# Phase-1 pipeline: layer-norm statistics on the vector engine split into two stages and rescheduled, with the token offset of the sync engine's loop computed once per group

A Trainium2 kernel in raw Bass, reviewed for correctness before it was run.

## The reference

~~~python
import numpy as np
import jax
import jax.numpy as jnp
def _softmax(x, axis=-1):
    return jax.nn.softmax(x, axis=axis)
def _gelu(x):
    return jax.nn.gelu(x, approximate=True)
def _silu(x):
    return jax.nn.silu(x)
def _sigmoid(x):
    return jax.nn.sigmoid(x)
def _layernorm(x, axis=-1, eps=1e-05):
    m = jnp.mean(x, axis=axis, keepdims=True)
    v = jnp.var(x, axis=axis, keepdims=True)
    return (x - m) / jnp.sqrt(v + eps)
def _scatter_add(tgt, idx, src, axis=0):
    return tgt.at[idx].add(src)
def _segment_sum(src, seg, n):
    return jax.ops.segment_sum(src, seg, n)
kernel_name = 'mk_adaln_d1_jaxref_r4_19d30b'
def setup_inputs(seed: int=0):
    np.random.seed(seed)
    _w = jnp.asarray
    def _L0_attn_setup():
        import jax, jax.numpy as jnp
        import numpy as np
        import math
        N_HEAD = 16
        HEAD_QKV = 256
        WM_DECAY_LENGTH = 512
        WM_DECAY_RATE = 1.0
        WM_ECHOIC = 16
        def decay_weight_matrix(n):
            dl = WM_DECAY_LENGTH - WM_ECHOIC + 1
            nums = jnp.linspace(0.0, 1.0, dl)
            decay_values = 1.0 - jnp.power(nums, 1.0 / (np.e * WM_DECAY_RATE))
            decay_values = jnp.concatenate([jnp.ones(WM_ECHOIC - 1), decay_values])
            decay_values = decay_values[:n]
            idx = jnp.arange(n)[:, None] - jnp.arange(n)[None, :]
            mat = decay_values[jnp.clip(idx, 0, n - 1)]
            return jnp.tril(mat).astype(jnp.float32)
        key = jax.random.key(seed)
        k1, k2, k3 = jax.random.split(key, 3)
        B, T, C = (2, 512, 256)
        x = jax.random.normal(k1, (B, T, C), dtype=jnp.float32)
        W_attn = jax.random.normal(k2, (C, 3 * HEAD_QKV), dtype=jnp.float32) * (1.0 / math.sqrt(C))
        W_proj = jax.random.normal(k3, (HEAD_QKV, C), dtype=jnp.float32) * (1.0 / math.sqrt(HEAD_QKV))
        return {'x': x, 'W_attn': W_attn, 'W_proj': W_proj}
    _L0_attn_in = _L0_attn_setup()
    def _L0_ffn_setup():
        import jax, jax.numpy as jnp
        import numpy as np
        ALPHA = 1.0
        key = jax.random.key(seed)
        ks = jax.random.split(key, 7)
        B, S, IN, OUT = (8, 2048, 256, 256)
        RANK, DDIM, UDIM = (4, 100, 50)
        return {'hidden_states': jax.random.normal(ks[0], (B, S, IN), dtype=jnp.float32), 'W': jax.random.normal(ks[1], (OUT, IN), dtype=jnp.float32) * 0.02, 'b': jax.random.normal(ks[2], (OUT,), dtype=jnp.float32) * 0.02, 'lora_down': jax.random.normal(ks[3], (RANK, DDIM), dtype=jnp.float32) * 0.1, 'lora_up': jax.random.normal(ks[4], (UDIM, RANK), dtype=jnp.float32) * 0.1, 'down_aux': jax.random.normal(ks[5], (DDIM, IN), dtype=jnp.float32) * 0.03, 'up_aux': jax.random.normal(ks[6], (OUT, UDIM), dtype=jnp.float32) * 0.03}
    _L0_ffn_in = _L0_ffn_setup()
    _L0_c = _w((lambda *s: np.random.randn(*s).astype(np.float32) * 0.05)(1, 256))
    _L0_wmod = _w((lambda *s: np.random.randn(*s).astype(np.float32) * 0.05)(256, 6 * 256) * 256 ** (-0.5))
    _d = {'L0_attn_x': _L0_attn_in['x'], 'L0_attn_W_attn': _L0_attn_in['W_attn'], 'L0_attn_W_proj': _L0_attn_in['W_proj'], 'L0_ffn_W': _L0_ffn_in['W'], 'L0_ffn_b': _L0_ffn_in['b'], 'L0_ffn_lora_down': _L0_ffn_in['lora_down'], 'L0_ffn_lora_up': _L0_ffn_in['lora_up'], 'L0_ffn_down_aux': _L0_ffn_in['down_aux'], 'L0_ffn_up_aux': _L0_ffn_in['up_aux'], 'L0_c': _L0_c, 'L0_wmod': _L0_wmod}
    _x0 = _d['L0_attn_x']
    _d['L0_attn_x'] = jax.random.normal(jax.random.fold_in(jax.random.key(seed), 1), (1, 4096, 256), dtype=_x0.dtype)
    del _x0
    return _d
def reference(L0_attn_x, L0_attn_W_attn, L0_attn_W_proj, L0_ffn_W, L0_ffn_b, L0_ffn_lora_down, L0_ffn_lora_up, L0_ffn_down_aux, L0_ffn_up_aux, L0_c, L0_wmod):
    def _L0_attn_ref(x, W_attn, W_proj):
        import jax, jax.numpy as jnp
        import numpy as np
        import math
        N_HEAD = 16
        HEAD_QKV = 256
        WM_DECAY_LENGTH = 512
        WM_DECAY_RATE = 1.0
        WM_ECHOIC = 16
        def decay_weight_matrix(n):
            dl = WM_DECAY_LENGTH - WM_ECHOIC + 1
            nums = jnp.linspace(0.0, 1.0, dl)
            decay_values = 1.0 - jnp.power(nums, 1.0 / (np.e * WM_DECAY_RATE))
            decay_values = jnp.concatenate([jnp.ones(WM_ECHOIC - 1), decay_values])
            decay_values = decay_values[:n]
            idx = jnp.arange(n)[:, None] - jnp.arange(n)[None, :]
            mat = decay_values[jnp.clip(idx, 0, n - 1)]
            return jnp.tril(mat).astype(jnp.float32)
        B, T, C = x.shape
        hd = HEAD_QKV // N_HEAD
        qkv = x @ W_attn
        q, k, v = jnp.split(qkv, 3, axis=-1)
        q = q.reshape(B, T, N_HEAD, hd).transpose(0, 2, 1, 3)
        k = k.reshape(B, T, N_HEAD, hd).transpose(0, 2, 1, 3)
        v = v.reshape(B, T, N_HEAD, hd).transpose(0, 2, 1, 3)
        att = jnp.einsum('bhqd,bhkd->bhqk', q, k) * (1.0 / math.sqrt(hd))
        causal = jnp.tril(jnp.ones((T, T), dtype=bool))
        att = jnp.where(causal, att, -jnp.inf)
        att = jax.nn.softmax(att, axis=-1)
        att = att * decay_weight_matrix(T)
        y = jnp.einsum('bhqk,bhkd->bhqd', att, v)
        y = y.transpose(0, 2, 1, 3).reshape(B, T, HEAD_QKV)
        return y @ W_proj
    def _L0_ffn_ref(hidden_states, W, b, lora_down, lora_up, down_aux, up_aux):
        import jax, jax.numpy as jnp
        import numpy as np
        ALPHA = 1.0
        lilora_weight = up_aux @ (lora_up @ (lora_down @ down_aux))
        base = jnp.einsum('bsi,oi->bso', hidden_states, W) + b
        delta = jnp.einsum('bsi,oi->bso', hidden_states, lilora_weight)
        return base + ALPHA * delta
    x = L0_attn_x
    mod = (_silu(L0_c) @ L0_wmod).reshape(L0_c.shape[0], 6, 1, -1)
    sa, ca, ga, sb, cb, gb = (mod[:, 0], mod[:, 1], mod[:, 2], mod[:, 3], mod[:, 4], mod[:, 5])
    ga = (2 * (ga >= 0) - 1) * jnp.maximum(jnp.abs(ga), 0.25)
    gb = (2 * (gb >= 0) - 1) * jnp.maximum(jnp.abs(gb), 0.25)
    h = _layernorm(x, axis=-1) * (1 + ca) + sa
    x = x + ga * _L0_attn_ref(h, L0_attn_W_attn, L0_attn_W_proj)
    h = _layernorm(x, axis=-1) * (1 + cb) + sb
    x = x + gb * _L0_ffn_ref(h, L0_ffn_W, L0_ffn_b, L0_ffn_lora_down, L0_ffn_lora_up, L0_ffn_down_aux, L0_ffn_up_aux)
    return x
_drawn_inputs = setup_inputs
def setup_inputs(seed=0):
    import zlib
    import numpy as np
    out = dict(_drawn_inputs(seed))
    spreads = {}
    factors = {'L0_attn_W_attn': 4.512,
     'L0_attn_W_proj': 4.462,
     'L0_ffn_b': 200.0,
     'L0_ffn_lora_down': 8.0,
     'L0_ffn_lora_up': 8.0,
     'L0_ffn_down_aux': 8.0,
     'L0_ffn_up_aux': 8.0,
     'L0_ffn_W': 8.0}
    for name, (base, spread) in spreads.items():
        noise = np.random.default_rng([zlib.crc32(name.encode()), seed]).standard_normal(out[name].shape)
        drawn = base * np.exp(spread * noise) if base else spread * noise
        out[name] = jnp.asarray(drawn.astype(out[name].dtype))
    for name, factor in factors.items():
        out[name] = (out[name] * factor).astype(out[name].dtype)
    return out
~~~

## The kernel before

This version passed the check below.

Parts that the change does not touch are left out, as marked.

~~~python
import concourse.bass as bass
from concourse import mybir
from contextlib import ExitStack
def kernel_body(nc, x, w_attn, w_proj, ffn_wT, ffn_b, lora_downT, lora_upT, down_aux, up_auxT,
                            cond_cols, w_mod, ident_in, causal_in, decay_rows, decay_cols, out):
    fp32 = mybir.dt.float32
    bf16 = mybir.dt.bfloat16
    ALU = mybir.AluOpType
    ACT = mybir.ActivationFunctionType
    AX_X = mybir.AxisListType.X
    P = 128
    T, C = x.shape
    CH = C // P
    NT = T // P
    NH, HD = 16, 16
    PARTS = 3
    PAIRS = [(0, 0), (0, 1), (0, 2), (1, 0), (1, 1), (2, 0)]
    SROWS = len(PAIRS) * HD
    G = 4
    GT = G * P
    NG = NT // G
    EPS = 1e-5
    BANK = 512
    CW = 2 * BANK
    RING = 3
    WIN = 5
    VR = 8
    SCORE_SCALE = -0.25
# ... lines 29 to 35 left out
    def jobs(i):
        nb = blocks(i)
        return [(0, min(3, nb))] + ([(3, nb)] if nb > 3 else [])
    NCMAX = chunks(NT - 1)
    first_multi = min(i for i in range(NT) if chunks(i) > 1)
# ... lines 41 to 43 left out
    BY_ACT = [False, True, False]
# ... lines 45 to 47 left out
    PER_TILE = {k: count_units(0, NH // 3, NH % 3, k) for k in (False, True)}
# ... lines 49 to 55 left out
    class Unit:
# ... lines 57 to 73 left out
        def groups_before_reuse(self):
            if isinstance(self.h, int) and self.h < 2:
                return self.i * GROUPS
            return self.q + (self.i * GROUPS + 1 + (self.s - 1) // 3)
        def all_jobs(self):
            return self.h * len(self.jobs) + alljobs_base[self.i]
        def back(self, lag):
            if isinstance(self.q, int):
                h = self.h - lag
                i = self.i
                if h < 0:
                    h, i = h + NH, i - 1
                return Unit(i, h // 3, h % 3) if i >= 0 else None
            s = self.s - lag
            return Unit(self.i, self.q + s // 3, s % 3)
    PEEL = 4
# ... lines 90 to 96 left out
    TLAG = 2
    GROUPS = 1 + (NH - 1) // 3
# ... lines 99 to 106 left out
    parts_d = nc.dram_tensor("parts_d", [PARTS, 2, C, T], bf16, kind="Internal").ap()
    v_d = nc.dram_tensor("v_d", [T, C], fp32, kind="Internal").ap()
    y_d = nc.dram_tensor("y_d", [T, C], fp32, kind="Internal").ap()
# ... lines 110 to 114 left out
    with ctx:
        def sb(name, shape, dt, scope=ctx):
            return scope.enter_context(nc.sbuf_tensor(name, shape, dt))
        def sem(name):
            return ctx.enter_context(nc.semaphore(name))
# ... lines 120 to 128 left out
        aux_loaded = sem("aux_loaded")
        x_loaded = [sem(f"x_loaded{b}") for b in range(2)]
        v_step = sem("v_step")
        a_step = sem("a_step")
        pe_step = sem("pe_step")
        stat6_done = sem("stat6_done")
        stats_ready = sem("stats_ready")
        std_ready = sem("std_ready")
        rstd_done = sem("rstd_done")
        xn_ready = sem("xn_ready")
        xnT_ready = sem("xnT_ready")
        hT_by_act = sem("hT_by_act")
        hT_by_dve = sem("hT_by_dve")
        kq_ready = sem("kq_ready")
        v_ready = sem("v_ready")
        kq_out = sem("kq_out")
        v_out = sem("v_out")
        high_ready = sem("high_ready")
        rest1_ready = sem("rest1_ready")
        mid_ready = sem("mid_ready")
        low_ready = sem("low_ready")
        parts_stored = [sem(f"parts_stored{b}") for b in range(2)]
        v_stored = [sem(f"v_stored{b}") for b in range(2)]
        k_loaded = sem("k_loaded")
        s1 = ExitStack()
        with s1:
            w0 = sb("w0", [P, 9 * CH * C], fp32, s1)
            wmod_t = w0[:, 0:6 * CH * C].rearrange("p (h n) -> p h n", h=CH)
            wa = w0[:, 6 * CH * C:].rearrange("p (h n) -> p h n", h=CH)
            wa_f = w0[:, 0:3 * CH * C].rearrange("p (h n) -> p h n", h=CH)
            hT_odd = w0[:, 3 * CH * C:3 * CH * C + CH * GT].rearrange("p (h t) -> p h t", h=CH)
            v_sb = w0[:, 6 * CH * C:6 * CH * C + G * C].rearrange("p (t c) -> p t c", t=G)
            ld_t = sb("ld_t", [100, 4], fp32, s1)
            lu_t = sb("lu_t", [4, 50], fp32, s1)
            da_t = sb("da_t", [100, C], fp32, s1)
            ua_t = sb("ua_t", [50, C], fp32, s1)
            b_row = sb("b_row", [1, C], fp32, s1)
            ones_t = sb("ones_t", [P, P], fp32, s1)
            cnd = sb("cnd", [P, CH], fp32, s1)
            sil = sb("sil", [P, CH], fp32, s1)
            tmp_c = sb("tmp_c", [P, CH], fp32, s1)
            kq32 = sb("kq32", [P, 2, 4, GT], fp32, s1)
            sil_bc = kq32[:, 0, 0, 0:CH * P].rearrange("p (h n) -> p h n", h=CH)
            sh_bc = kq32[:, 0, 1, 0:2 * CH * P].rearrange("p (a h n) -> p a h n", a=2, h=CH)
            mod_c = sb("mod_c", [P, 4, CH], fp32, s1)
            gates = sb("gates", [P, 2, C], fp32, s1)
            kq_bias = sb("kq_bias", [P, 4], fp32, s1)
            v_bias = sb("v_bias", [P, C], fp32, s1)
            a2_t = sb("a2_t", [4, C], fp32, s1)
            a3_t = sb("a3_t", [50, C], fp32, s1)
            xs = sb("xs", [P, 2, G, C], fp32, s1)
            xn = sb("xn", [P, G, C], fp32, s1)
            gsign = xn[:, 0:2, :]
            st6 = sb("st6", [P, G, 6], fp32, s1)
            mv = sb("mv", [P, 2, G, 2], fp32, s1)
            sd = sb("sd", [P, 2, G], fp32, s1)
            rsd = sb("rsd", [P, 2, G], fp32, s1)
            hT = [sb("hT", [P, CH, GT], fp32, s1)[:], hT_odd]
            part = [sb(f"part{n}", [P, 4, GT], bf16, s1) for n in range(PARTS)]
            pt_ps = s1.enter_context(nc.psum_tensor("pt_ps", [P, CH, GT], fp32))
            kq_ps = s1.enter_context(nc.psum_tensor("kq_ps", [P, 4, GT], fp32))
            v_ps = s1.enter_context(nc.psum_tensor("v_ps", [P, G, C], fp32))
            w_ps = kq_ps
            KQ_OFF = [C, C + P, 0, P]
            SHIFT_A, SCALE_A, SHIFT_B, SCALE_B = range(4)
            MOD_OF = [0, 1, 3, 4]
            wa_d = w_attn.rearrange("(h p) n -> p h n", p=P)
            PE_MOD, PE_BIAS, PE_A2, PE_A3, PE_LW, PE_FB = range(1, 7)
            V_EPS, V_SIL, V_SH, V_BIAS, V_A2, V_A3, V_WF, V_DONE = 2, 7, 13, 22, 27, 28, 30, 36
            block = s1.enter_context(nc.Block())
            @block.sync
            def _(sp):
                for dst, src in ((cnd[:], cond_cols), (wmod_t, w_mod.rearrange("(h p) n -> p h n", p=P)),
                                 (wa, wa_d), (ident[:], ident_in)):
                    sp.dma_start(dst, src).then_inc(w_loaded, 16)
                def load_x(g, b):
                    sp.dma_start(xs[:, b], x_tiles[:, bass.ds(g * G, G), :]).then_inc(x_loaded[b], 16)
                load_x(0, 0)
                load_x(1, 1)
                for dst, src in ((wp_g[:], w_proj.rearrange("(h p) n -> p h n", p=P)),
                                 (wf_g[:], ffn_wT.rearrange("(h p) n -> p h n", p=P)),
                                 (ld_t[:], lora_downT), (lu_t[:], lora_upT), (da_t[:], down_aux),
                                 (ua_t[:], up_auxT), (b_row[:], ffn_b), (causal[:], causal_in)):
                    sp.dma_start(dst, src).then_inc(aux_loaded, 16)
                def body(g, b, k, first, last):
                    if last >= 2:
                        sp.wait_ge(xn_ready, g + 1)
                        load_x(g + 2, b)
                    tok = bass.ds(g * GT, GT)
                    for n, ready in ((0, high_ready), (None, v_out), (1, mid_ready), (2, low_ready)):
                        sp.wait_ge(ready, g + 1)
                        if n is None:
                            sp.dma_start(v_tiles[:, bass.ds(g * G, G), :], v_sb).then_inc(v_stored[b], 16)
                            continue
                        for kq in range(2):
                            sp.dma_start(parts_d[n, kq].rearrange("(m p) t -> p m t", p=P)[:, :, tok],
                                         part[n][:, 2 * kq:2 * kq + 2, :]).then_inc(parts_stored[b], 16)
                    sp.wait_ge(parts_stored[b], (k + 1) * 96)
                    for j, (_, kp) in enumerate(PAIRS):
                        sp.dma_start(k_stack[HD * j:HD * (j + 1), :, tok],
                                     parts_d[kp, 0, :, tok].rearrange("(h d) t -> d h t", d=HD)).then_inc(k_loaded, 16)
                paired(sp, NG, body)
                sp.wait_ge(k_loaded, 16 * len(PAIRS) * NG)
                for b in range(2):
                    sp.wait_ge(v_stored[b], 16 * (NG // 2))
            @block.scalar
            def _(act):
                act.wait_ge(w_loaded, 64)
                nc.scalar.activation(tmp_c[:], cnd[:], ACT.Exp, scale=-1.0).then_inc(a_step, 1)
                act.wait_ge(v_step, V_EPS)
                def std(g, b):
                    act.wait_ge(stats_ready, g + 1)
                    nc.scalar.activation(sd[:, b, :], mv[:, b, :, 1], ACT.Sqrt, bias=eps_t[:, 0:1]).then_inc(std_ready, 1)
                def half_hT(g, b):
                    act.wait_ge(xnT_ready, g + 1)
                    nc.scalar.copy(hT[b][:, 0, :], pt_ps[:, 0, :]).then_inc(hT_by_act, 1)
                std(0, 0)
                act.wait_ge(v_step, V_BIAS)
                half_hT(0, 0)
                std(1, 1)
                def body(g, b, k, first, last):
                    if first >= 2:
                        act.wait_ge(low_ready, g - 1)
                    elif first == 0:
                        act.wait_ge(v_step, V_DONE)
                    for m in range(4):
                        act.wait_ge(kq_ready, g * 4 + (m + 1))
                        nc.scalar.activation(kq32[:, b, m, :], kq_ps[:, m, :], ACT.Identity, bias=kq_bias[:, m:m + 1]
                                             ).then_inc(kq_out, 1)
                    if last >= 1:
                        if first >= 1:
                            act.wait_ge(v_ready, g)
                        half_hT(g + 1, 1 - b)
                    if first >= 1:
                        act.wait_ge(parts_stored[1 - b], (k + b) * 96)
                    act.wait_ge(kq_out, g * 4 + 4)
                    nc.scalar.copy(part[0][:], kq32[:, b]).then_inc(high_ready, 1)
                    if last >= 2:
                        std(g + 2, b)
                    act.wait_ge(rest1_ready, g + 1)
                    nc.scalar.copy(part[1][:], kq32[:, b]).then_inc(mid_ready, 1)
                paired(act, NG, body)
            @block.gpsimd
            def _(pool):
                def body(g, b, k, first, last):
                    pool.wait_ge(mid_ready, g + 1)
                    nc.gpsimd.tensor_tensor(part[2][:], kq32[:, b], part[1][:], ALU.subtract).then_inc(low_ready, 1)
                paired(pool, NG, body)
            steps = [0]
            @block.vector
            def _(dve):
                def step(ins):
                    steps[0] += 1
                    ins.then_inc(v_step, 1)
                    return steps[0]
                def serial(ins):
                    dve.wait_ge(v_step, step(ins))
                step(nc.vector.memset(ones_t[:], 1.0))
                serial(nc.vector.memset(eps_t[:], EPS))
                assert steps[0] == V_EPS
                dve.wait_ge(a_step, 1)
                serial(nc.vector.tensor_scalar_add(tmp_c[:], tmp_c[:], 1.0))
                serial(nc.vector.reciprocal(tmp_c[:], tmp_c[:]))
                serial(nc.vector.tensor_tensor(sil[:], cnd[:], tmp_c[:], ALU.mult))
                for cc in range(CH):
                    n = step(nc.vector.tensor_scalar(sil_bc[:, cc, :], ones_t[:], sil[:, cc:cc + 1], None, ALU.mult))
                assert n == V_SIL
                dve.wait_ge(pe_step, PE_MOD)
                serial(nc.vector.tensor_copy(mod_c[:], w_ps[:, 2, 0:8].rearrange("p (v h) -> p v h", h=CH)))
                g2 = gates[:].rearrange("p a c -> p (a c)")
                s2 = gsign.rearrange("p a c -> p (a c)")
                serial(nc.vector.tensor_copy(g2, w_ps[:, 0, :]))
                for a, v in ((0, SHIFT_A), (1, SHIFT_B)):
                    for cc in range(CH):
                        n = step(nc.vector.tensor_scalar(sh_bc[:, a, cc, :], ones_t[:], mod_c[:, v, cc:cc + 1], None, ALU.mult))
                assert n == V_SH
                for v in (SCALE_A, SCALE_B):
                    serial(nc.vector.tensor_scalar_add(mod_c[:, v, :], mod_c[:, v, :], 1.0))
                dve.wait_ge(pe_step, PE_BIAS)
                for cc in range(CH):
                    step(nc.vector.tensor_scalar(wa_f[:, cc, 0:C], wa[:, cc, 0:C], mod_c[:, SCALE_A, cc:cc + 1],
                                                 SCORE_SCALE, ALU.mult, ALU.mult))
                    step(nc.vector.tensor_scalar(wa_f[:, cc, C:3 * C], wa[:, cc, C:3 * C],
                                                 mod_c[:, SCALE_A, cc:cc + 1], None, ALU.mult))
                step(nc.vector.tensor_copy(kq_bias[:, 0:2], w_ps[:, 2, 0:2]))
                step(nc.vector.tensor_scalar(kq_bias[:, 2:4], w_ps[:, 2, 2:4], SCORE_SCALE, None, ALU.mult))
                serial(nc.vector.tensor_copy(v_bias[:], w_ps[:, 1, 0:C]))
                assert steps[0] == V_BIAS
                serial(nc.vector.tensor_scalar(s2, g2, 0.0, 2.0, ALU.is_ge, ALU.mult))
                serial(nc.vector.tensor_scalar_add(s2, s2, -1.0))
                serial(nc.vector.tensor_tensor(g2, g2, s2, ALU.mult))
                serial(nc.vector.scalar_tensor_tensor(g2, g2, 0.25, s2, ALU.max, ALU.mult))
                dve.wait_ge(pe_step, PE_A2)
                assert step(nc.vector.tensor_copy(a2_t[:], w_ps[0:4, 3, 0:C])) == V_A2
                dve.wait_ge(pe_step, PE_A3)
                assert step(nc.vector.tensor_copy(a3_t[:], w_ps[0:50, 3, 0:C])) == V_A3
                dve.wait_ge(pe_step, PE_LW)
                for cc in range(CH):
                    serial(nc.vector.tensor_tensor(wf_g[:, cc, :], wf_g[:, cc, :], w_ps[:, 3, C * cc:C * (cc + 1)], ALU.add))
                assert steps[0] == V_WF
                dve.wait_ge(aux_loaded, 128)
                dve.wait_ge(pe_step, PE_FB)
                for cc in range(CH):
                    step(nc.vector.tensor_tensor(wp_g[:, cc, :], wp_g[:, cc, :], gates[:, 0, :], ALU.mult))
                    step(nc.vector.scalar_tensor_tensor(wf_g[:, cc, :], wf_g[:, cc, :], mod_c[:, SCALE_B, cc:cc + 1],
                                                        gates[:, 1, :], ALU.mult, ALU.mult))
                step(nc.vector.tensor_tensor(f_bias[:], w_ps[:, 0, 0:C], gates[:, 1, :], ALU.mult))
                serial(nc.vector.tensor_copy(ident_b[:], ident[:]))
                assert steps[0] == V_DONE
                def stats(g, b, k):
                    dve.wait_ge(x_loaded[b], (k + 1) * 16)
                    for t in range(G):
                        last = nc.vector.bn_stats(st6[:, t, :], xs[:, b, t, :])
                    last.then_inc(stat6_done, 1)
                    dve.wait_ge(stat6_done, g + 1)
                    for t in range(G):
                        last = nc.vector.bn_aggr(mv[:, b, t, :], st6[:, t, :])
                    last.then_inc(stats_ready, 1)
                def normalise(g, b):
                    dve.wait_ge(std_ready, g + 1)
                    nc.vector.reciprocal(rsd[:, b, :], sd[:, b, :]).then_inc(rstd_done, 1)
                    dve.wait_ge(rstd_done, g + 1)
                    for t in range(G):
                        last = nc.vector.tensor_scalar(xn[:, t, :], xs[:, b, t, :], mv[:, b, t, 0:1],
                                                       rsd[:, b, t:t + 1], ALU.subtract, ALU.mult)
                    last.then_inc(xn_ready, 1)
                def half_hT(g, b):
                    dve.wait_ge(xnT_ready, g + 1)
                    nc.vector.tensor_copy(hT[b][:, 1, :], pt_ps[:, 1, :]).then_inc(hT_by_dve, 1)
                stats(0, 0, 0)
                dve.wait_ge(stats_ready, 1)
                normalise(0, 0)
                stats(1, 1, 0)
                half_hT(0, 0)
                def body(g, b, k, first, last):
                    if last >= 1:
                        dve.wait_ge(xnT_ready, g + 1)
                        dve.wait_ge(stats_ready, g + 2)
                        normalise(g + 1, 1 - b)
                    if last >= 2:
                        stats(g + 2, b, k + 1)
                    if last >= 1:
                        if first >= 1:
                            dve.wait_ge(v_ready, g)
                        half_hT(g + 1, 1 - b)
                    dve.wait_ge(high_ready, g + 1)
                    nc.vector.tensor_tensor(kq32[:, b], kq32[:, b], part[0][:], ALU.subtract).then_inc(rest1_ready, 1)
                    dve.wait_ge(v_ready, g + 1)
                    if first >= 1:
                        dve.wait_ge(v_stored[1 - b], (k + b) * 16)
                    nc.vector.tensor_tensor(v_sb, v_ps[:], v_bias[:].unsqueeze(1).to_broadcast([P, G, C]),
                                            ALU.add).then_inc(v_out, 1)
                paired(dve, NG, body)
            @block.tensor
            def _(pe):
                pe.wait_ge(w_loaded, 64)
                pe.wait_ge(v_step, V_SIL)
                for a, v in ((0, 2), (1, 5)):
                    for cc in range(CH):
                        nc.tensor.matmul(w_ps[:, 0, C * a:C * (a + 1)], sil_bc[:, cc, :], wmod_t[:, cc, C * v:C * (v + 1)],
                                         start=(cc == 0), stop=(cc == CH - 1))
                for a, v in enumerate(MOD_OF):
                    for hf in range(CH):
                        for cc in range(CH):
                            last = nc.tensor.matmul(w_ps[:, 2, 2 * a + hf:2 * a + hf + 1],
                                                    wmod_t[:, cc, C * v + P * hf:C * v + P * (hf + 1)],
                                                    sil[:, cc:cc + 1], start=(cc == 0), stop=(cc == CH - 1))
                last.then_inc(pe_step, 1)
                pe.wait_ge(v_step, V_SH)
                for m in range(4):
                    for cc in range(CH):
                        nc.tensor.matmul(w_ps[:, 2, m:m + 1], wa[:, cc, KQ_OFF[m]:KQ_OFF[m] + P],
                                         mod_c[:, SHIFT_A, cc:cc + 1], start=(cc == 0), stop=(cc == CH - 1))
                for cc in range(CH):
                    last = nc.tensor.matmul(w_ps[:, 1, 0:C], sh_bc[:, 0, cc, :], wa[:, cc, 2 * C:3 * C],
                                            start=(cc == 0), stop=(cc == CH - 1))
                last.then_inc(pe_step, 1)
                pe.wait_ge(aux_loaded, 128)
                nc.tensor.matmul(w_ps[0:4, 3, 0:C], ld_t[:], da_t[:], start=True, stop=True).then_inc(pe_step, 1)
                pe.wait_ge(v_step, V_A2)
                nc.tensor.matmul(w_ps[0:50, 3, 0:C], lu_t[:], a2_t[:], start=True, stop=True).then_inc(pe_step, 1)
                pe.wait_ge(v_step, V_A3)
                for cc in range(CH):
                    last = nc.tensor.matmul(w_ps[:, 3, C * cc:C * (cc + 1)], a3_t[:, P * cc:P * (cc + 1)], ua_t[:],
                                            start=True, stop=True)
                last.then_inc(pe_step, 1)
                pe.wait_ge(v_step, V_WF)
                for cc in range(CH):
                    nc.tensor.matmul(w_ps[:, 0, 0:C], sh_bc[:, 1, cc, :], wf_g[:, cc, :], start=(cc == 0), stop=False)
                nc.tensor.matmul(w_ps[:, 0, 0:C], ones_t[0:1, :], b_row[:], start=False, stop=True).then_inc(pe_step, 1)
                pe.wait_ge(v_step, V_DONE)
                def transposes(g):
                    pe.wait_ge(xn_ready, g + 1)
                    for t in range(G):
                        for cc in range(CH):
                            last = nc.tensor.transpose(pt_ps[:, cc, P * t:P * (t + 1)], xn[:, t, P * cc:P * (cc + 1)], ident[:])
                    last.then_inc(xnT_ready, 1)
                transposes(0)
                def body(g, b, k, first, last):
                    pe.wait_ge(hT_by_act, g + 1)
                    pe.wait_ge(hT_by_dve, g + 1)
                    for m in range(4):
                        if first >= 1:
                            pe.wait_ge(kq_out, g * 4 + (m - 3))
                        for cc in range(CH):
                            mm = nc.tensor.matmul(kq_ps[:, m, :], wa_f[:, cc, KQ_OFF[m]:KQ_OFF[m] + P], hT[b][:, cc, :],
                                                  start=(cc == 0), stop=(cc == CH - 1))
                        mm.then_inc(kq_ready, 1)
                    if last >= 1:
                        transposes(g + 1)
                    if first >= 1:
                        pe.wait_ge(v_out, g)
                    for t in range(G):
                        for cc in range(CH):
                            mm = nc.tensor.matmul(v_ps[:, t, :], hT[b][:, cc, P * t:P * (t + 1)], wa_f[:, cc, 2 * C:3 * C],
                                                  start=(cc == 0), stop=(cc == CH - 1))
                    mm.then_inc(v_ready, 1)
                paired(pe, NG, body)
        q_loaded = [sem(f"q_loaded{b}") for b in range(2)]
        vals_loaded = [sem(f"vals_loaded{b}") for b in range(2)]
        decay_loaded = sem("decay_loaded")
        chunk_ready = sem("chunk_ready")
        max_ready = sem("max_ready")
        exp_done = sem("exp_done")
        decayed = sem("decayed")
        job_ready = sem("job_ready")
        job_out = {False: sem("job_out_dve"), True: sem("job_out_act")}
        staged = sem("staged")
        group_done = sem("group_done")
        group_out = sem("group_out")
        back_ready = sem("back_ready")
# ... lines 460 to 466 left out
        with s2:
# ... lines 468 to 473 left out
            TC = 32
# ... lines 475 to 486 left out
            s_ps = s2.enter_context(nc.psum_tensor("s_ps", [P, RING, CW], fp32))
            t_ps = s2.enter_context(nc.psum_tensor("t_ps", [P, BANK], fp32))
            g_ps = s2.enter_context(nc.psum_tensor("g_ps", [P, BANK], fp32))
            block = s2.enter_context(nc.Block())
            @block.sync
            def _(sp):
                sp.dma_start(dec_r[:], decay_rows).then_inc(decay_loaded, 16)
                sp.dma_start(dec_c[:], decay_cols).then_inc(decay_loaded, 16)
                def store_y(i):
                    sp.wait_ge(y_out, i + 1)
                    sp.dma_start(y_tiles[:, i, :], y_sb[:, i % 2, :]).then_inc(y_stored[i % 2], 16)
                for m in range(NT // 2):
                    if m >= 2:
                        sp.wait_ge(chunk_ready, chunk_base[2 * m - 2])
                    for j, (qp, _) in enumerate(PAIRS):
                        sp.dma_start(q_stack[HD * j:HD * (j + 1), m % 2, :, :],
                                     parts_d[qp, 1, :, 2 * P * m:2 * P * (m + 1)].rearrange("(h d) t -> d h t", d=HD)
                                     ).then_inc(q_loaded[m % 2], 16)
                    if m >= VR // 2:
                        sp.wait_ge(staged, GROUPS * (2 * m - VR + WIN + 1))
                    sp.dma_start(vals[:, (2 * m) % VR:(2 * m) % VR + 2, :], v_tiles[:, 2 * m:2 * m + 2, :]
                                 ).then_inc(vals_loaded[m % 2], 16)
                    for i in (2 * m - 4, 2 * m - 3):
# ... lines 510 to 513 left out
                for b in range(2):
                    sp.wait_ge(y_stored[b], 16 * (NT // 2))
            def score_chunk(pe, u, c):
                k0, k1 = chunk_keys(u.i, c)
# ... lines 518 to 522 left out
                for o in range(0, k1 - k0, BANK):
                    n = min(BANK, k1 - k0 - o)
                    diag = c == 0 and k0 + o + n == k1
                    last = nc.tensor.matmul(s_ps[:, b, o:o + n], q, k_stack[:, u.h, k0 + o:k0 + o + n],
                                            start=True, stop=not diag)
# ... lines 528 to 530 left out
            def transpose_job(pe, u, j):
                if j == 0:
                    if u.by_act:
                        pe.wait_ge(decayed, u.kind_units() + 1)
                    else:
                        pe.wait_ge(exp_done, u.chunk(0) + 1)
                prev = u if j > 0 else u.back(1)
                if prev is not None:
                    pe.wait_ge(job_out[prev.by_act], prev.evacs(prev.by_act) + (j if j > 0 else len(prev.jobs)))
                if j == 0 and isinstance(u.h, int) and u.h == 1 and u.i > 0:
                    pe.wait_ge(y_out, u.i)
                w0 = min(CW, (u.i + 1) * P)
# ... lines 543 to 547 left out
            def group_heads(u):
                return [u] if isinstance(u.h, int) and u.h == 0 else [u.back(2), u.back(1), u]
            def values_group(pe, u):
                n = u.q + u.i * GROUPS
# ... lines 552 to 554 left out
                pe.wait_ge(staged, n + 1)
                if not (isinstance(n, int) and n == 0):
                    pe.wait_ge(group_out, n)
                heads = group_heads(u)
                vs = vstage0 if len(heads) == 1 else vstage
                nb = blocks(u.i)
                for b in range(nb):
# ... lines 562 to 565 left out
            def turn_back(pe, i):
                last_t = Unit(i + 1, 0, 0) if i + 1 < NT else Unit(i, (NH - 1) // 3, (NH - 1) % 3)
                k = last_t.by_act
                pe.wait_ge(job_out[k], last_t.evacs(k) + len(last_t.jobs))
                pe.wait_ge(group_out, GROUPS * (i + 1))
                for g in range(GROUPS):
                    w = TC if g == 0 else 3 * TC
                    o = 0 if g == 0 else TC + 3 * TC * (g - 1)
                    last = nc.tensor.transpose(t_ps[:, o:o + w], yT_sb[0:w, g, :], ident[0:w, 0:w])
                last.then_inc(back_ready, 1)
            @block.tensor
            def _(pe):
                def body(u, peeled):
                    t = u.back(TLAG)
                    if peeled == 0 and u.i % 2 == 0:
                        pe.wait_ge(q_loaded[(u.i // 2) % 2], 96 * (u.i // 4 + 1))
                    score_chunk(pe, u, 0)
                    if peeled is None and u.s == 0:
                        values_group(pe, u.back(3))
                    if peeled == 2 and u.i > 0:
                        values_group(pe, Unit(u.i - 1, (NH - 1) // 3, 0))
                    if peeled == 3:
# ... lines 588 to 592 left out
                    if u.nc > 1:
                        score_chunk(pe, u, 1)
                    if t is not None and len(t.jobs) > 1:
                        transpose_job(pe, t, 1)
                    for c in range(2, u.nc):
# ... lines 598 to 605 left out
            def evacuate(eng, u, j, by_act):
# ... lines 607 to 616 left out
                if by_act:
                    ins = nc.scalar.copy(dst, src)
                else:
                    d0 = WIN - blocks(u.i) + b0
                    ins = nc.vector.tensor_tensor(dst, src, dec_c[:, d0:d0 + b1 - b0, :], ALU.mult)
                ins.then_inc(job_out[by_act], 1)
            @block.scalar
            def _(act):
# ... lines 625 to 642 left out
                def body(u, peeled):
# ... lines 644 to 649 left out
                    for c in range(2, u.nc):
                        exponential(u, c)
                    if peeled == 0 and u.i > 0 and chunks(u.i - 1) > 1:
                        weights(u.i - 1)
                for i in range(NT):
# ... lines 655 to 661 left out
            def _(pool):
# ... lines 663 to 672 left out
                def stage(i, q, heads):
                    nb = blocks(i)
                    kt = i + 1 - nb
                    vs, h = (vstage0, 0) if heads == 1 else (vstage, q * 3 + 1)
                    done = 0
                    while done < nb:
                        r = (kt + done) % VR
                        n = min(nb - done, VR - r)
                        src = vals[:, r:r + n, bass.ds(h * HD, heads * HD)].rearrange("p b (j d) -> p b j d", d=HD)
                        last = nc.gpsimd.tensor_copy(vs[:, done:done + n, :, 0:HD], src)
                        done += n
# ... lines 684 to 687 left out
                def body(u, peeled):
                    if peeled == 0 and u.i > 0:
                        last_group(u.i - 1)
                    if peeled == 1:
                        if u.i % 2 == 0:
                            pool.wait_ge(vals_loaded[(u.i // 2) % 2], 16 * (u.i // 4 + 1))
                        stage(u.i, 0, 1)
                    if peeled is None and u.s == 1:
                        k = u.q - 1
                        pool.wait_ge(group_done, k + (GROUPS * u.i + 1))
# ... lines 698 to 705 left out
            def _(dve):
# ... lines 707 to 743 left out
                def group_to_sb(u):
                    n = u.q + u.i * GROUPS
                    dve.wait_ge(group_done, n + 1)
                    if u.i > 0 and isinstance(u.h, int) and u.h == 0:
                        dve.wait_ge(back_ready, u.i)
                    w = TC * len(group_heads(u))
                    nc.vector.tensor_copy(yT_sb[0:w, u.q, :], g_ps[0:w, 0:P]).then_inc(group_out, 1)
                def body(u, peeled):
                    t = u.back(TLAG)
                    maximum(u, 0)
                    if peeled == 3 and u.i > 0:
                        finish(u.i - 1)
                    evacuate(dve, t, 0, False)
# ... lines 757 to 761 left out
                    if u.i > 0:
                        if peeled == 0 and chunks(u.i - 1) > 1:
                            spreads(u.i - 1)
                        if peeled == 1:
# ... lines 766 to 768 left out
                    if peeled == 3:
                        group_to_sb(Unit(u.i, 0, 0))
                    if peeled is None and u.s == 0:
                        group_to_sb(u.back(3))
                for i in range(NT):
# ... lines 774 to 783 left out
        NB = NT // B3
# ... lines 785 to 800 left out
        with s3:
# ... lines 802 to 813 left out
            yT_ps = s3.enter_context(nc.psum_tensor("yT_ps", [P, 2, B3, CH, P], fp32))
            at_ps = s3.enter_context(nc.psum_tensor("at_ps", [P, 2, B3, C], fp32))
            nT_ps = s3.enter_context(nc.psum_tensor("nT_ps", [P, 2, B3, CH, P], fp32))
            ff_ps = s3.enter_context(nc.psum_tensor("ff_ps", [P, 2, B3, C], fp32))
            block = s3.enter_context(nc.Block())
            @block.sync
            def _(sp):
                def load(m):
                    sp.dma_start(yy[:, m % 2], y_tiles[:, B3 * m:B3 * (m + 1), :]).then_inc(xy_loaded[m % 2], 16)
                    sp.dma_start(x_sb[:, m % 2], x_tiles[:, B3 * m:B3 * (m + 1), :]).then_inc(xy_loaded[m % 2], 16)
                load(0)
                load(1)
                for m in range(NB):
                    if m + 2 < NB:
                        sp.wait_ge(x2_done, m + 1)
                        load(m + 2)
                    sp.wait_ge(o_ready, m + 1)
                    sp.dma_start(out_tiles[:, B3 * m:B3 * (m + 1), :], o_sb[:, m % 2]).then_inc(o_stored[m % 2], 16)
                for b in range(2):
                    sp.wait_ge(o_stored[b], 16 * (NB // 2))
            @block.tensor
            def _(pe):
# ... lines 836 to 952 left out
def kernel(**inputs):
# ... lines 954 to 959 left out
    P, WIN, LENGTH, ECHOIC = 128, 5, 512, 16
# ... lines 961 to 979 left out
    for name, v in ins.items():
        v = _np.ascontiguousarray(v)
        arrays[f"{name}_dram"] = v
        args.append(nc.dram_tensor(f"{name}_dram", v.shape, _mybir.dt.from_np(v.dtype), kind="ExternalInput").ap())
    out = nc.dram_tensor("out_dram", ins["x"].shape, _mybir.dt.float32, kind="ExternalOutput").ap()
# ... lines 985 to 988 left out
~~~

## The change

The change takes the wait for `bn_stats` completion off the vector engine's critical path. `stats` now issues only the `bn_stats` instructions, and a new `means` issues the `bn_aggr` instructions later, behind `half_hT`, when the statistics have long landed. The prologue computes statistics for groups 0 and 1 before the first `normalise`. On the sync engine, `g * GT` is put in a register once per group in the looped body, so the DMAs of a group share it.

~~~diff
--- before.py
+++ after.py
@@ -210,12 +210,12 @@
                                  (ld_t[:], lora_downT), (lu_t[:], lora_upT), (da_t[:], down_aux),
                                  (ua_t[:], up_auxT), (b_row[:], ffn_b), (causal[:], causal_in)):
                     sp.dma_start(dst, src).then_inc(aux_loaded, 16)
                 def body(g, b, k, first, last):
+                    tok = bass.ds(sp.snap(g * GT) if first >= 2 and last >= 2 else g * GT, GT)
                     if last >= 2:
                         sp.wait_ge(xn_ready, g + 1)
                         load_x(g + 2, b)
-                    tok = bass.ds(g * GT, GT)
                     for n, ready in ((0, high_ready), (None, v_out), (1, mid_ready), (2, low_ready)):
                         sp.wait_ge(ready, g + 1)
                         if n is None:
                             sp.dma_start(v_tiles[:, bass.ds(g * G, G), :], v_sb).then_inc(v_stored[b], 16)
@@ -339,9 +339,9 @@
                     dve.wait_ge(x_loaded[b], (k + 1) * 16)
                     for t in range(G):
                         last = nc.vector.bn_stats(st6[:, t, :], xs[:, b, t, :])
                     last.then_inc(stat6_done, 1)
-                    dve.wait_ge(stat6_done, g + 1)
+                def means(g, b):
                     for t in range(G):
                         last = nc.vector.bn_aggr(mv[:, b, t, :], st6[:, t, :])
                     last.then_inc(stats_ready, 1)
                 def normalise(g, b):
@@ -355,11 +355,14 @@
                 def half_hT(g, b):
                     dve.wait_ge(xnT_ready, g + 1)
                     nc.vector.tensor_copy(hT[b][:, 1, :], pt_ps[:, 1, :]).then_inc(hT_by_dve, 1)
                 stats(0, 0, 0)
-                dve.wait_ge(stats_ready, 1)
+                dve.wait_ge(stat6_done, 1)
+                means(0, 0)
+                stats(1, 1, 0)
+                dve.wait_ge(stat6_done, 2)
+                means(1, 1)
                 normalise(0, 0)
-                stats(1, 1, 0)
                 half_hT(0, 0)
                 def body(g, b, k, first, last):
                     if last >= 1:
                         dve.wait_ge(xnT_ready, g + 1)
@@ -369,9 +372,13 @@
                         stats(g + 2, b, k + 1)
                     if last >= 1:
                         if first >= 1:
                             dve.wait_ge(v_ready, g)
+                        if last >= 2:
+                            dve.wait_ge(stat6_done, g + 3)
                         half_hT(g + 1, 1 - b)
+                    if last >= 2:
+                        means(g + 2, b)
                     dve.wait_ge(high_ready, g + 1)
                     nc.vector.tensor_tensor(kq32[:, b], kq32[:, b], part[0][:], ALU.subtract).then_inc(rest1_ready, 1)
                     dve.wait_ge(v_ready, g + 1)
                     if first >= 1:
~~~

## The check

The check is the build for the chip, then a run in the instruction-level simulator with its race detector on. The run must end, and the outputs must be finite and agree with the reference within bounds. The ways it can end:

A. it passes
B. a data race: two accesses to the same memory (SBUF, PSUM or DRAM) that nothing orders, a PSUM bank conflict among them
C. a semaphore race: a wait that different increments can meet, or an increment or clear that is not ordered with a wait and can change what the wait sees
D. deadlock or hang: instructions wait on each other for ever, whether the build finds the cycle, the simulator stops, or the run times out
E. NaN or inf turns up in an output or on the way
F. wrong values: finite, but they differ from the reference by more than the check allows
G. a read of memory that was never written or still holds another tile's data, or an access out of bounds
H. the build refuses the kernel: no space, an operand or instruction that the hardware rules do not allow, or a check of the builder such as low-precision accumulation
I. the chip stops the program with an error

## The review, before the run

T = 4096, so NT = 32, G = 4 and NG = 8. The guards show groups 0, 1, 6 and 7 treated specially; the body with `first >= 2 and last >= 2` is the looped one.

**`st6`, the riskiest buffer.** It has one copy, `[P, G, 6]`. `bn_stats` writes it and `bn_aggr` reads it, both on the vector engine.
- Read after write: the prologue waits `stat6_done` 1 before `means(0, 0)` and 2 before `means(1, 1)`. In the body, `dve.wait_ge(stat6_done, g + 3)` stands before `half_hT`, hence before `means(g + 2, b)`. `stats(g + 2, ...)` makes increment number g + 3, so the value is exact (g = 0: 3, g = 5: 8).
- Write after read in the body: `dve.wait_ge(stats_ready, g + 2)` proves that `means(g + 1)` finished before `stats(g + 2)` overwrites `st6`. Safe.
- Write after read in the prologue: `means(0, 0)` is followed directly by `stats(1, 1, 0)`. The old `dve.wait_ge(stats_ready, 1)` is gone, and the only wait between them is `x_loaded[1]`, which says nothing about `bn_aggr`. Only the engine's program order separates the four reads from the four writes. The Trainium skill page "VectorE: DVE Perf Modes" calls the queue strict FIFO, has the next op start after the pipe drains, and documents stale data only for read-after-write. An earlier read cannot see a later in-order write, so the values are right. A detector that demands a semaphore for this same-engine pair would report a race.

**`mv`.** `normalise(0, 0)` lost its direct `stats_ready` wait. It still waits `std_ready` 1, which ACT raises after its own `stats_ready` wait of 1, so the order holds transitively. The passing version already relies on such a chain: Pool's `part[2]` write is ordered after the stores through ACT's `parts_stored` wait and `mid_ready`. For reuse, `means(g + 2, b)` overwrites the slot that `std(g, b)` and `normalise(g, b)` read. The first is covered by `std_ready` g + 1. The second is covered by `xnT_ready` g + 1, which PE raises after `xn_ready` g + 1.

**`sd`, `rsd`, `xn`, `xs`.** `std(g + 2, b)` waits `stats_ready` g + 3, which comes after the reciprocal of group g. `xn` is still guarded by `xnT_ready`. `load_x(g + 2, b)` waits `xn_ready` g + 1, and the `bn_stats` of that slot was waited for earlier.

**Deadlock.** In body g, ACT raises `high_ready` before `std(g + 2, b)` waits `stats_ready` g + 3. The vector engine reaches `means(g + 2)` after `half_hT(g + 1)`, which needs `xnT_ready` g + 2 and `v_ready` g. PE's `transposes(g + 1)` needs `xn_ready` g + 2, raised earlier in the same vector body. None of these needs `std(g + 2)`. Afterwards `high_ready` g + 1 is available, and ACT's `rest1_ready` wait comes after `std`. No cycle. In the prologue, `x_loaded[1]` depends only on a load already issued.

**Totals.** `stat6_done` and `stats_ready` each reach 8: two increments in the prologue and six in bodies 0 to 5. Each has a single producer engine, so reaching 2 early does not confuse ACT's wait for 1.

**Sync engine.** The condition on `sp.snap(g * GT)` selects only the looped body, so plain integers are not snapped. Each DMA is issued before the next rewrite of the register, and the addresses equal the old ones. A residual risk is that snapping an expression is refused at build or loses its bounds.

**PSUM and numerics.** `pt_ps` halves are separate banks, with ACT and DVE on one each. No arithmetic changes and no new uninitialised read appears.

The least trusted place is `means(0, 0)` followed by `stats(1, 1, 0)` on the single `st6`. It is judged safe by in-order execution.

A 0.63, B 0.26, C 0.02, D 0.02, E 0.01, F 0.01, G 0.01, H 0.03, I 0.01.

Forecast: A

## The result

The version failed with a data race.

~~~text
RaceCondition: Single-core race (core 0)
WRITE(st6) without proper synchronization with prior op READ(st6) which is DVE instruction #41, but this WRITE is only synchronized with DVE instructions through #40.
Prior Instruction I-556 : DVE BNStatsAggregate wait:S[stat6_done]>=1 out=[dt.float32@mv_set:[[16, 128], [1, 2]]] in=[dt.float32@st6_set:[[24, 128], [1, 6]]] 
Current Instruction I-561 : DVE BNStats wait:S[x_loaded1]>=16 out=[dt.float32@st6_set:[[24, 128], [1, 6]]] in=[dt.float32@xs_set+1024:[[2048, 128], [1, 256]]] 
~~~

## The repair

A later version passed the same check. Against the failing version:

~~~diff
--- before.py
+++ after.py
@@ -173,19 +173,19 @@
             mod_c = sb("mod_c", [P, 4, CH], fp32, s1)
             gates = sb("gates", [P, 2, C], fp32, s1)
             kq_bias = sb("kq_bias", [P, 4], fp32, s1)
             v_bias = sb("v_bias", [P, C], fp32, s1)
             a2_t = sb("a2_t", [4, C], fp32, s1)
             a3_t = sb("a3_t", [50, C], fp32, s1)
             xs = sb("xs", [P, 2, G, C], fp32, s1)
             xn = sb("xn", [P, G, C], fp32, s1)
             gsign = xn[:, 0:2, :]
-            st6 = sb("st6", [P, G, 6], fp32, s1)
+            st6 = sb("st6", [P, 2, G, 6], fp32, s1)
             mv = sb("mv", [P, 2, G, 2], fp32, s1)
             sd = sb("sd", [P, 2, G], fp32, s1)
             rsd = sb("rsd", [P, 2, G], fp32, s1)
             hT = [sb("hT", [P, CH, GT], fp32, s1)[:], hT_odd]
             part = [sb(f"part{n}", [P, 4, GT], bf16, s1) for n in range(PARTS)]
             pt_ps = s1.enter_context(nc.psum_tensor("pt_ps", [P, CH, GT], fp32))
             kq_ps = s1.enter_context(nc.psum_tensor("kq_ps", [P, 4, GT], fp32))
             v_ps = s1.enter_context(nc.psum_tensor("v_ps", [P, G, C], fp32))
             w_ps = kq_ps
@@ -205,35 +205,36 @@
                     sp.dma_start(xs[:, b], x_tiles[:, bass.ds(g * G, G), :]).then_inc(x_loaded[b], 16)
                 load_x(0, 0)
                 load_x(1, 1)
                 for dst, src in ((wp_g[:], w_proj.rearrange("(h p) n -> p h n", p=P)),
                                  (wf_g[:], ffn_wT.rearrange("(h p) n -> p h n", p=P)),
                                  (ld_t[:], lora_downT), (lu_t[:], lora_upT), (da_t[:], down_aux),
                                  (ua_t[:], up_auxT), (b_row[:], ffn_b), (causal[:], causal_in)):
                     sp.dma_start(dst, src).then_inc(aux_loaded, 16)
                 def body(g, b, k, first, last):
-                    tok = bass.ds(sp.snap(g * GT) if first >= 2 and last >= 2 else g * GT, GT)
+                    tok = bass.ds(g * GT, GT)
                     if last >= 2:
                         sp.wait_ge(xn_ready, g + 1)
                         load_x(g + 2, b)
                     for n, ready in ((0, high_ready), (None, v_out), (1, mid_ready), (2, low_ready)):
                         sp.wait_ge(ready, g + 1)
                         if n is None:
                             sp.dma_start(v_tiles[:, bass.ds(g * G, G), :], v_sb).then_inc(v_stored[b], 16)
                             continue
                         for kq in range(2):
                             sp.dma_start(parts_d[n, kq].rearrange("(m p) t -> p m t", p=P)[:, :, tok],
                                          part[n][:, 2 * kq:2 * kq + 2, :]).then_inc(parts_stored[b], 16)
                     sp.wait_ge(parts_stored[b], (k + 1) * 96)
                     for j, (_, kp) in enumerate(PAIRS):
                         sp.dma_start(k_stack[HD * j:HD * (j + 1), :, tok],
                                      parts_d[kp, 0, :, tok].rearrange("(h d) t -> d h t", d=HD)).then_inc(k_loaded, 16)
-                paired(sp, NG, body)
+                for g in range(NG):
+                    body(g, g % 2, g // 2, min(g, 2), min(NG - 1 - g, 2))
                 sp.wait_ge(k_loaded, 16 * len(PAIRS) * NG)
                 for b in range(2):
                     sp.wait_ge(v_stored[b], 16 * (NG // 2))
             @block.scalar
             def _(act):
                 act.wait_ge(w_loaded, 64)
                 nc.scalar.activation(tmp_c[:], cnd[:], ACT.Exp, scale=-1.0).then_inc(a_step, 1)
                 act.wait_ge(v_step, V_EPS)
                 def std(g, b):
@@ -332,41 +333,42 @@
                     step(nc.vector.tensor_tensor(wp_g[:, cc, :], wp_g[:, cc, :], gates[:, 0, :], ALU.mult))
                     step(nc.vector.scalar_tensor_tensor(wf_g[:, cc, :], wf_g[:, cc, :], mod_c[:, SCALE_B, cc:cc + 1],
                                                         gates[:, 1, :], ALU.mult, ALU.mult))
                 step(nc.vector.tensor_tensor(f_bias[:], w_ps[:, 0, 0:C], gates[:, 1, :], ALU.mult))
                 serial(nc.vector.tensor_copy(ident_b[:], ident[:]))
                 assert steps[0] == V_DONE
                 def stats(g, b, k):
                     dve.wait_ge(x_loaded[b], (k + 1) * 16)
                     for t in range(G):
-                        last = nc.vector.bn_stats(st6[:, t, :], xs[:, b, t, :])
+                        last = nc.vector.bn_stats(st6[:, b, t, :], xs[:, b, t, :])
                     last.then_inc(stat6_done, 1)
                 def means(g, b):
                     for t in range(G):
-                        last = nc.vector.bn_aggr(mv[:, b, t, :], st6[:, t, :])
+                        last = nc.vector.bn_aggr(mv[:, b, t, :], st6[:, b, t, :])
                     last.then_inc(stats_ready, 1)
                 def normalise(g, b):
                     dve.wait_ge(std_ready, g + 1)
                     nc.vector.reciprocal(rsd[:, b, :], sd[:, b, :]).then_inc(rstd_done, 1)
                     dve.wait_ge(rstd_done, g + 1)
                     for t in range(G):
                         last = nc.vector.tensor_scalar(xn[:, t, :], xs[:, b, t, :], mv[:, b, t, 0:1],
                                                        rsd[:, b, t:t + 1], ALU.subtract, ALU.mult)
                     last.then_inc(xn_ready, 1)
                 def half_hT(g, b):
                     dve.wait_ge(xnT_ready, g + 1)
                     nc.vector.tensor_copy(hT[b][:, 1, :], pt_ps[:, 1, :]).then_inc(hT_by_dve, 1)
                 stats(0, 0, 0)
                 dve.wait_ge(stat6_done, 1)
                 means(0, 0)
                 stats(1, 1, 0)
                 dve.wait_ge(stat6_done, 2)
                 means(1, 1)
+                dve.wait_ge(stats_ready, 1)
                 normalise(0, 0)
                 half_hT(0, 0)
                 def body(g, b, k, first, last):
                     if last >= 1:
                         dve.wait_ge(xnT_ready, g + 1)
                         dve.wait_ge(stats_ready, g + 2)
                         normalise(g + 1, 1 - b)
                     if last >= 2:
                         stats(g + 2, b, k + 1)
~~~

## Which parts matter

Each of these was run through the same check:

- the repair without its part at lines 214 to 214 (from `tok = bass.ds(sp.snap(g * GT) if first >= 2 and last >= 2 else g * GT,`) of the failing version: passed the check
- the repair without its part at lines 230 to 230 (from `paired(sp, NG, body)`) of the failing version: passed the check
- the repair without its part at lines 364 to 364 (from `normalise(0, 0)`) of the failing version: passed the check
- only the part of the repair at lines 182 to 182 (from `st6 = sb("st6", [P, G, 6], fp32, s1)`) of the failing version: was refused by the build ("AssertionError: bn_stats output free size must be 6, got 24 /   line 992, in kernel: kernel_body(nc, *args, out) /   line 278, in kernel_body: @block.vector")
- only the part of the repair at lines 341 to 341 (from `last = nc.vector.bn_stats(st6[:, t, :], xs[:, b, t, :])`) of the failing version: was refused by the build ("IndexError: too many indices for AP: access pattern is 3-dimensional, but 4 were indexed /   line 992, in kernel: kernel_body(nc, *args, out) /   line 278, in kernel_body: @block.vector")
- only the part of the repair at lines 345 to 345 (from `last = nc.vector.bn_aggr(mv[:, b, t, :], st6[:, t, :])`) of the failing version: was refused by the build ("IndexError: too many indices for AP: access pattern is 3-dimensional, but 4 were indexed /   line 992, in kernel: kernel_body(nc, *args, out) /   line 278, in kernel_body: @block.vector")

## Why

The fault is in the vector engine's prologue. `means(0, 0)` issues four `bn_aggr` that read `st6[:, t, :]`. `stats(1, 1, 0)` follows at once and issues four `bn_stats` that write the same four rows. `st6` has a single copy, `[P, G, 6]`, and no semaphore tells the writes that the reads have finished.

The message fits this line by line. The prior instruction is a `BNStatsAggregate` with `wait:S[stat6_done]>=1`, which is the wait in front of `means(0, 0)`. It reads `st6` at offset 0, so it is the first `bn_aggr`, t = 0.

The current instruction is a `BNStats` with `wait:S[x_loaded1]>=16`, the wait at the head of `stats(1, 1, 0)`. Its input is at `xs_set+1024`, and G * C = 4 * 256 = 1024, so it reads `xs[:, 1, 0, :]`. It writes `st6` row 0.

The vector engine had last waited on its own progress through `stat6_done` at 1, raised by the last `bn_stats` of group 0. That proves completion up to there. The `bn_aggr` behind it, DVE instruction #41, is not covered: the write is "only synchronized with DVE instructions through #40". The `x_loaded[1]` wait concerns a DMA and proves nothing about `bn_aggr`.

The earlier version had `dve.wait_ge(stats_ready, 1)` between the first `bn_aggr` instructions and `stats(1, 1, 0)`. The change removed that wait and moved `stats(1, 1, 0)` directly behind `means(0, 0)`. The loop body has no such gap: `dve.wait_ge(stats_ready, g + 2)` stands before `stats(g + 2, b, k + 1)`.

The repair that counts is three lines together: `st6 = sb("st6", [P, 2, G, 6], fp32, s1)` and the two uses `st6[:, b, t, :]`. Group 1's `bn_stats` then write slot 1 while group 0's `bn_aggr` read slot 0, so the two accesses share no bytes. Slot 0 is next written by `stats(2, ...)` in body 0, after the wait for `stats_ready` 2. The conflict is removed, not hidden.

Each of the three lines alone is refused by the build, because the shape and the indices no longer match.

The other parts have nothing to do with the fault. Tried one at a time, the repair passes with the `sp.snap` line kept (in the repair's unrolled sync loop, so on plain integers), with `paired(sp, NG, body)` kept, and without the new `dve.wait_ge(stats_ready, 1)` before `normalise(0, 0)`. That last wait stands after `stats(1, 1, 0)`, so it cannot order the reported pair. `normalise(0, 0)` is covered through `std_ready`, which the scalar engine raises only after its own `stats_ready` wait.

The three `st6` lines with all three other parts left out at once were not run. Putting `dve.wait_ge(stats_ready, 1)` back between `means(0, 0)` and `stats(1, 1, 0)`, with one `st6`, should also remove the race, at the price of a stall (not run). Whether the failing version's values would have agreed with the reference is not shown.

## On a chip

Harm on a chip is unlikely, but nothing shown measures this case. The Trainium skill's "PSUM — Partial Sum Buffer" calls the vector engine's queue strict FIFO, and its "VectorE: DVE Perf Modes" measures stale data between two vector ops only for a read after a write, cured there by one intervening vector op. Here it is a write after a read, and by the code three vector instructions lie between the read and the write of each `st6` row, so the judgement is an inference from those pages and the code.

## The review in hindsight

The review found the exact pair, said the old wait was gone, and wrote "A detector that demands a semaphore for this same-engine pair would report a race." It named the cause, gave B 0.26, and chose A.

The step that went wrong is "It is judged safe by in-order execution." It answered whether the values come out right, while the check also asks whether the accesses are ordered by a wait. That the detector would accept program order for a write after a read was assumed and not checked.

The code offered evidence against it. The passing version waited on the vector engine's own `stats_ready` before `st6` was rewritten, both in the prologue and in the body through `dve.wait_ge(stats_ready, g + 2)`. The review itself used that body wait as proof of safety, and then accepted its absence in the prologue.

The judgement that `normalise(0, 0)` is ordered through `std_ready` held up: the run that left the extra wait out passed. The `sp.snap` line passed with the sync engine's loop unrolled; no run shown passed with it in a looped trip. The words "strict FIFO" that the review credits to "VectorE: DVE Perf Modes" do not stand on that page.

## What to carry to other kernels

When a wait is moved or deleted, list every pair of accesses it ordered, including same-engine pairs: `dve.wait_ge(stats_ready, 1)` also guarded the next overwrite of `st6`. This race detector does not take program order on the vector engine as ordering a write after a read; it wants a semaphore wait or an explicit drain between them, or separate bytes. When two stages of a single-buffered scratch are moved next to each other, check what orders each overwrite: a wait or an explicit drain, or a second slot, whose own reuse must still be ordered by a wait or an explicit drain. Check the prologue as strictly as the loop body.
